# A change to a kernel

A Trainium2 kernel in Tile for eight cores. Each change is traced through the code before it is run; then its result is given, and at the end why.

## The inputs

From the reference program:

~~~python
kernel_name = 'mk_flamingo_gated_d1_seqx_r2_091c78'
~~~

The reference program's inputs, by name, type and shape, before any split over the cores:

~~~text
x: bfloat16 [16, 256, 512]
ctx_1024: bfloat16 [16, 256, 512]
g_xattn: bfloat16 [1]
g_ffn: bfloat16 [1]
L0_xattn_Wq: bfloat16 [512, 512]
L0_xattn_Wk: bfloat16 [512, 512]
L0_xattn_Wv: bfloat16 [512, 512]
L0_xattn_Wo: bfloat16 [512, 512]
L0_xattn_bo: bfloat16 [512]
L0_ffn_router_w: bfloat16 [512, 8]
L0_ffn_w_gate: bfloat16 [8, 512, 256]
L0_ffn_w_up: bfloat16 [8, 512, 256]
L0_ffn_w_down: bfloat16 [8, 256, 512]
L0_ffn_ws_gate: bfloat16 [512, 512]
L0_ffn_ws_up: bfloat16 [512, 512]
L0_ffn_ws_down: bfloat16 [512, 512]
~~~

## The kernel

This version passes the check below.

~~~python
from concourse import mybir, bass
from concourse.libnrt import PhysicalAddress, get_dma_mask_from_physical, logical_to_physical_core_id
from concourse.masks import make_identity
BF = mybir.dt.bfloat16
F32 = mybir.dt.float32
AF = mybir.ActivationFunctionType
ALU = mybir.AluOpType
AX = mybir.AxisListType
SCALE = float(1.0 / (32.0 ** 0.5))
NEG = -1.0e30
def input_shard_spec():
    cores = ("core_a", "core_b", "hbm")
    return {"x": (cores, None, None), "ctx_1024": (cores, None, None)}
def kernel(tc, ins, outs):
    nc = tc.nc
    x, ctx, out = ins["x"], ins["ctx_1024"], outs[0]
    from contextlib import ExitStack
    with ExitStack() as st:
        sb = st.enter_context(tc.sbuf_pool(name="sb", bufs=1))
        wk = st.enter_context(tc.sbuf_pool(name="wk", bufs=2))
        ps = st.enter_context(tc.psum_pool(name="ps", bufs=1))
        def bank(dtype=F32, shape=None, tag="m", bufs=2, name="m"):
            return ps.tile(shape or [128, 512], dtype, tag=tag, bufs=bufs, name=name)
        every = []
        PE = mybir.EngineType.PE
        warm = sb.tile([128, 512], BF, name="warm")
        nc.vector.memset(warm[:], 0.0)
        half = sb.tile([128, 4], F32, name="half")
        nc.vector.memset(half[:], -0.5)
        tdum = sb.tile([128, 1], F32, name="tdum")
        nc.scalar.activation(out=tdum[:], in_=half[:, 0:1], func=AF.Exp)
        ident = sb.tile([128, 128], BF, name="ident")
        make_identity(nc, ident[:])
        maskU = sb.tile([128, 2, 128], BF, name="maskU")
        nc.gpsimd.memset(maskU[:], 0.0)
        nc.gpsimd.affine_select(
            out=maskU[:], in_=maskU[:], pattern=[[0, 2], [-1, 128]], compare_op=ALU.is_ge,
            fill=NEG, base=0, channel_multiplier=1,
        )
        xs = sb.tile([128, 4, 512], BF, name="xs")
        cT = [sb.tile([128, 4, 256], BF, name=f"cT{b}") for b in range(2)]
        xv = x.rearrange("b (t p) d -> p (b t) d", p=128)
        wkq = sb.tile([128, 8, 512], BF, name="wkq", tag="big0")
        wvo = sb.tile([128, 8, 512], BF, name="wvo", tag="big1")
        wT = {"k": wkq[:, 0:4, :], "q": wkq[:, 4:8, :], "v": wvo[:, 0:4, :], "o": wvo[:, 4:8, :]}
        wraw = {"q": sb.tile([128, 4, 512], BF, name="wraw", tag="cw0")[:]}
        gx = sb.tile([128, 2], BF, name="gx")
        bo = sb.tile([128, 512], BF, name="bo")
        rw = sb.tile([128, 4, 8], BF, name="rw")
        wsg = sb.tile([128, 4, 512], BF, name="wsg")
        wsu = sb.tile([128, 4, 512], BF, name="wsu")
        wsd = sb.tile([128, 4, 512], BF, name="wsd")
        cflat = ctx.rearrange("b t d -> (b t) d")
        qv = ins["L0_xattn_Wq"].rearrange("(a p) d -> p a d", p=128)
        nc.sync.dma_start(out=xs[:, 0, :], in_=xv[:, 0, :])
        nc.scalar.dma_start(out=xs[:, 1, :], in_=xv[:, 1, :])
        nc.sync.dma_start_transpose(out=wT["k"][:, :, 0:256], in_=ins["L0_xattn_Wk"][0:256, :])
        nc.sync.dma_start_transpose(out=cT[0][:], in_=cflat[0:256, :])
        nc.scalar.dma_start(out=wraw["q"][:, 0:2, :], in_=qv[:, 0:2, :])
        nc.sync.dma_start_transpose(out=wT["k"][:, :, 256:512], in_=ins["L0_xattn_Wk"][256:512, :])
        nc.scalar.dma_start(out=wraw["q"][:, 2:4, :], in_=qv[:, 2:4, :])
        nc.sync.dma_start_transpose(out=wT["v"], in_=ins["L0_xattn_Wv"][:, :])
        nc.scalar.dma_start(out=xs[:, 2:4, :], in_=xv[:, 2:4, :])
        nc.sync.dma_start_transpose(out=cT[1][:], in_=cflat[256:512, :])
        nc.sync.dma_start_transpose(out=wT["o"], in_=ins["L0_xattn_Wo"][:, :])
        nc.gpsimd.dma_start(out=gx[:, 0:1], in_=ins["g_xattn"].rearrange("(a o) -> a o", a=1).broadcast_to([128, 1]))
        nc.gpsimd.dma_start(out=gx[:, 1:2], in_=ins["g_ffn"].rearrange("(a o) -> a o", a=1).broadcast_to([128, 1]))
        nc.gpsimd.dma_start(out=rw[:], in_=ins["L0_ffn_router_w"].rearrange("(a p) e -> p a e", p=128))
        nc.gpsimd.dma_start(out=bo[:], in_=ins["L0_xattn_bo"].rearrange("(a o) -> a o", a=1).broadcast_to([128, 512]))
        nc.sync.dma_start(out=wsg[:], in_=ins["L0_ffn_ws_gate"].rearrange("(a p) f -> p a f", p=128))
        nc.sync.dma_start(out=wsu[:], in_=ins["L0_ffn_ws_up"].rearrange("(a p) f -> p a f", p=128))
        wg, wu, wd = [], [], []
        for e in range(8):
            g = sb.tile([128, 4, 256], BF, name=f"wg{e}")
            u = sb.tile([128, 4, 256], BF, name=f"wu{e}")
            wg.append(g)
            wu.append(u)
        def load_gu():
            for e in range(8):
                nc.sync.dma_start(out=wg[e][:], in_=ins["L0_ffn_w_gate"][e].rearrange("(a p) f -> p a f", p=128))
                yield 1
                nc.sync.dma_start(out=wu[e][:], in_=ins["L0_ffn_w_up"][e].rearrange("(a p) f -> p a f", p=128))
                yield 1
        gu_loads = load_gu()
        for _ in range(4):
            next(gu_loads)
        for e in range(0, 8, 2):
            wd.append(sb.tile([128, 2, 2, 512], BF, name=f"wd{e}"))
        def load_down():
            nc.gpsimd.dma_start(out=wsd[:], in_=ins["L0_ffn_ws_down"].rearrange("(a p) f -> p a f", p=128))
            for e2 in range(4):
                nc.gpsimd.dma_start(
                    out=wd[e2][:], in_=ins["L0_ffn_w_down"][2 * e2 : 2 * e2 + 2].rearrange("e (a p) d -> p e a d", p=128)
                )
        def evac(out_ap, in_ap, eng):
            if eng == "a":
                nc.scalar.copy(out=out_ap, in_=in_ap)
            else:
                nc.vector.tensor_copy(out=out_ap, in_=in_ap)
        def ln_stats(src, nt, name):
            mv = sb.tile([128, nt, 2], F32, name=f"mv{name}")
            for t in range(nt):
                bs = wk.tile([128, 6], F32, name="bs")
                nc.vector.bn_stats(out=bs[:], in_=src[:, t, :])
                nc.vector.bn_aggr(out=mv[:, t, :], in_=bs[:])
            rs = sb.tile([128, nt], F32, name=f"rs{name}")
            nc.vector.tensor_scalar(out=rs[:], in0=mv[:, :, 1], scalar1=1e-5, scalar2=None, op0=ALU.add)
            nc.gpsimd.tensor_tensor(out=rs[:], in0=rs[:], in1=half[:, 0:nt], op=ALU.pow)
            return mv, rs
        def ln_norm(src, nt, st_, dst):
            mv, rs = st_
            for t in range(nt):
                nc.vector.tensor_scalar(
                    out=dst[:, t, :], in0=src[:, t, :], scalar1=mv[:, t, 0:1], scalar2=rs[:, t : t + 1],
                    op0=ALU.subtract, op1=ALU.mult,
                )
        def transpose_tok(src, dst, eng, tag="m"):
            pt = bank(BF, [128, 4, 256], tag=tag)
            for kd in range(4):
                for t in range(2):
                    nc.tensor.transpose(pt[:, kd, t * 128 : (t + 1) * 128], src[:, t, kd * 128 : (kd + 1) * 128], ident[:])
            for q in range(2):
                evac(dst[q] if isinstance(dst[q], bass.AP) else dst[q][:], pt[:, 2 * q : 2 * q + 2, :], eng[q])
        def transpose_w(n, half_, tag, eng):
            pt = bank(BF, [128, 4, 256], tag=tag)
            for kd in range(4):
                for o in range(2):
                    nc.tensor.transpose(
                        pt[:, kd, o * 128 : (o + 1) * 128], wraw[n][:, 2 * half_ + o, kd * 128 : (kd + 1) * 128], ident[:]
                    )
            dst = wT[n][:, :, half_ * 256 : (half_ + 1) * 256]
            if eng == "b":
                evac(dst[:, 0:2, :], pt[:, 0:2, :], "v")
                evac(dst[:, 2:4, :], pt[:, 2:4, :], "a")
            else:
                evac(dst, pt[:], eng)
            yield 530
        xT = [[sb.tile([128, 2, 256], BF, name=f"xT{b}_{q}") for q in range(2)] for b in range(2)]
        heads = {}
        vA = [sb.tile([128, 2, 16, 33], BF, name=f"vA{b}") for b in range(2)]
        xn = sb.tile([128, 4, 512], BF, name="xn", tag="cw1")
        for b in range(2):
            nc.gpsimd.memset(vA[b][:, :, :, 32:33], 1.0)
        def proj_T(n, b, hp, eng, tag="m", split=False):
            n_og = 1 if split else 2
            for g0 in range(2 * hp, 2 * hp + 2, n_og):
                p = bank(F32, [128, n_og, 256], tag=tag)
                dst = sb.tile([128, n_og, 256], BF, name=f"{n}T{b}_{g0}")
                for o2 in range(n_og):
                    og = g0 + o2
                    for kd in range(4):
                        nc.tensor.matmul(
                            p[:, o2, :], lhsT=wT[n][:, kd, og * 128 : (og + 1) * 128],
                            rhs=cT[b][:, kd, :] if n == "k" else xT[b][kd // 2][:, kd % 2, :],
                            start=(kd == 0), stop=(kd == 3),
                        )
                    heads[n, b, og] = dst[:, o2, :]
                    if o2 < n_og - 1:
                        yield 525
                if n == "k":
                    evac(dst[:], p[:], eng)
                elif eng == "a":
                    nc.scalar.mul(out=dst[:], in_=p[:], mul=SCALE)
                else:
                    nc.vector.tensor_scalar(out=dst[:], in0=p[:], scalar1=SCALE, scalar2=None, op0=ALU.mult)
                yield 525
        def proj_v(b, t, eng, tag="m", h0=0, nh=16):
            p = bank(F32, [128, nh * 32], tag=tag)
            for kd in range(4):
                nc.tensor.matmul(
                    p[:], lhsT=cT[b][:, kd, t * 128 : (t + 1) * 128], rhs=wT["v"][:, kd, h0 * 32 : (h0 + nh) * 32],
                    start=(kd == 0), stop=(kd == 3),
                )
                if kd == 1:
                    yield 33 * nh
            evac(vA[b][:, t, h0 : h0 + nh, 0:32], p[:].rearrange("p (h d) -> p h d", h=nh), eng)
            yield 33 * nh
        def run(g):
            for _ in g:
                pass
        ysb = [sb.tile([128, 2, 512], BF, name=f"ysb{b}") for b in range(2)]
        def att_S(u):
            b, og, hf = u["id"]
            rs = (2 * hf, 2 * hf + 1)
            S = ps.tile([128, 2, 512], F32, tag="s", bufs=2, name="s")
            for i, r in enumerate(rs):
                nc.tensor.matmul(
                    S[:, i, :].rearrange("p (a k) -> p a k", a=4)[:, 0:3:2, :], lhsT=ident[:], rhs=maskU[:],
                    start=True, stop=False, skip_group_check=True,
                )
            for i, r in enumerate(rs):
                sl = slice(32 * r, 32 * r + 32)
                nc.tensor.matmul(
                    S[:, i, 0:128], lhsT=heads["q", b, og][sl, 0:128], rhs=heads["k", b, og][sl, 0:128],
                    start=False, stop=True, tile_position=(32 * r, 0), skip_group_check=True,
                )
            for i, r in enumerate(rs):
                sl = slice(32 * r, 32 * r + 32)
                nc.tensor.matmul(
                    S[:, i, 128:384], lhsT=heads["q", b, og][sl, 128:256], rhs=heads["k", b, og][sl, 0:256],
                    start=False, stop=True, tile_position=(32 * r, 0), skip_group_check=True,
                )
            m0 = wk.tile([128, 2], F32, name="m0", bufs=3)
            m1 = wk.tile([128, 2], F32, name="m1", bufs=3)
            nc.vector.tensor_reduce(out=m0[:], in_=S[:, :, 0:128], axis=AX.X, op=ALU.max, negate=True)
            nc.vector.tensor_reduce(out=m1[:], in_=S[:, :, 128:384], axis=AX.X, op=ALU.max, negate=True)
            E_ = wk.tile([128, 2, 384], BF, name="E_", bufs=4)
            for i in range(2):
                nc.scalar.activation(out=E_[:, i, 0:128], in_=S[:, i, 0:128], func=AF.Exp, bias=m0[:, i : i + 1])
            for i in range(2):
                nc.scalar.activation(out=E_[:, i, 128:384], in_=S[:, i, 128:384], func=AF.Exp, bias=m1[:, i : i + 1])
            u["E"] = E_
        def att_T(u, eng):
            u["P"] = wk.tile([128, 2, 384], BF, name="P", bufs=4)
            if eng == "dma":
                nc.sync.dma_start_transpose(
                    out=u["P"][:].rearrange("p h (c q) -> p (h c) q", c=3), in_=u["E"][:].rearrange("p h k -> p (h k)")
                )
                return
            pp = bank(BF, [128, 2, 384], tag="a")
            for i in range(2):
                for k3 in range(3):
                    nc.tensor.transpose(pp[:, i, k3 * 128 : (k3 + 1) * 128], u["E"][:, i, k3 * 128 : (k3 + 1) * 128], ident[:])
            evac(u["P"][:], pp[:], eng)
        def att_V(u):
            b, og, hf = u["id"]
            P = u["P"]
            Y = bank(F32, [128, 2, 2, 33], tag="a")
            for i in range(2):
                h = og * 4 + 2 * hf + i
                nc.tensor.matmul(Y[:, 0, i, :], lhsT=P[:, i, 0:128], rhs=vA[b][:, 0, h, :], start=True, stop=True)
                nc.tensor.matmul(Y[:, 1, i, :], lhsT=P[:, i, 128:256], rhs=vA[b][:, 0, h, :], start=True, stop=False)
                nc.tensor.matmul(Y[:, 1, i, :], lhsT=P[:, i, 256:384], rhs=vA[b][:, 1, h, :], start=False, stop=True)
            rc = wk.tile([128, 2, 2, 1], F32, name="rc", bufs=3)
            nc.vector.reciprocal(out=rc[:], in_=Y[:, :, :, 32:33])
            nc.vector.tensor_tensor(
                out=ysb[b][:, :, (og * 4 + 2 * hf) * 32 : (og * 4 + 2 * hf + 2) * 32].rearrange("p a (h d) -> p a h d", h=2),
                in0=Y[:, :, :, 0:32], in1=rc[:].broadcast_to([128, 2, 2, 32]), op=ALU.mult,
            )
        tg = sb.tile([128, 2], F32, name="tg")
        xb = sb.tile([128, 4, 512], F32, name="xb", tag="big2")
        tgbo = sb.tile([128, 512], F32, name="tgbo")
        yT = [sb.tile([128, 4, 256], BF, name=f"yT{b}") for b in range(2)]
        x2 = [sb.tile([128, 2, 512], F32, name=f"x2_{b}") for b in range(2)]
        x2n = [sb.tile([128, 2, 512], BF, name=f"x2n{b}") for b in range(2)]
        x2T = [sb.tile([128, 4, 256], BF, name=f"x2T{b}") for b in range(2)]
        wbc = [None, None]
        def post_steps(b):
            keep = {}
            def flip(src, dst):
                if b == 0:
                    transpose_tok(src, [dst[:, 0:2, :], dst[:, 2:4, :]], "aa" if dst is yT[b] else "vv", tag="m")
                else:
                    for t in range(2):
                        nc.sync.dma_start_transpose(out=dst[:, :, t * 128 : (t + 1) * 128], in_=src[:, t, :])
            def s0():
                flip(ysb[b], yT[b])
            def s1(t):
                p = bank(tag="ma"[b])
                for kd in range(4):
                    nc.tensor.matmul(
                        p[:], lhsT=yT[b][:, kd, t * 128 : (t + 1) * 128], rhs=wT["o"][:, kd, :],
                        start=(kd == 0), stop=(kd == 3),
                    )
                nc.vector.scalar_tensor_tensor(
                    out=x2[b][:, t, :], in0=p[:], scalar=tg[:, 0:1], in1=xb[:, 2 * b + t, :], op0=ALU.mult, op1=ALU.add
                )
                if t == 1:
                    keep["ln"] = ln_stats(x2[b], 2, f"f{b}")
            def s1b():
                ln_norm(x2[b], 2, keep["ln"], x2n[b])
            def s2():
                flip(x2n[b], x2T[b])
            wts = sb.tile([128, 2, 8], BF, name=f"wts{b}")
            def s3():
                lp = bank(F32, [128, 2, 8], tag="a")
                for t in range(2):
                    for kd in range(4):
                        nc.tensor.matmul(
                            lp[:, t, :], lhsT=x2T[b][:, kd, t * 128 : (t + 1) * 128], rhs=rw[:, kd, :],
                            start=(kd == 0), stop=(kd == 3),
                        )
                lg = sb.tile([128, 2, 8], F32, name=f"lg{b}")
                nc.vector.tensor_copy(out=lg[:], in_=lp[:])
                srt = sb.tile([128, 2, 8], F32, name=f"srt{b}")
                ew = sb.tile([128, 2, 8], F32, name=f"ew{b}")
                sm = sb.tile([128, 2], F32, name=f"sm{b}")
                for t in range(2):
                    nc.vector.max(out=srt[:, t, :], in_=lg[:, t, :])
                nm = sb.tile([128, 2], F32, name=f"nm{b}")
                nc.vector.tensor_scalar(out=nm[:], in0=srt[:, :, 0], scalar1=-1.0, scalar2=None, op0=ALU.mult)
                for t in range(2):
                    nc.scalar.activation(
                        out=ew[:, t, :], in_=lg[:, t, :], func=AF.Exp, bias=nm[:, t : t + 1], accum_out=sm[:, t : t + 1]
                    )
                keep.update(lg=lg, srt=srt, ew=ew, sm=sm)
            def s3b():
                lg, srt, ew, sm = keep["lg"], keep["srt"], keep["ew"], keep["sm"]
                rsm = sb.tile([128, 2], F32, name=f"rsm{b}")
                nc.vector.reciprocal(out=rsm[:], in_=sm[:])
                for t in range(2):
                    nc.vector.scalar_tensor_tensor(
                        out=ew[:, t, :], in0=lg[:, t, :], scalar=srt[:, t, 5:6], in1=ew[:, t, :], op0=ALU.is_ge, op1=ALU.mult
                    )
                    nc.vector.tensor_scalar(
                        out=wts[:, t, :], in0=ew[:, t, :], scalar1=rsm[:, t : t + 1], scalar2=None, op0=ALU.mult
                    )
                wbc[b] = sb.tile([128, 8, 256], BF, name=f"wbc{b}", tag=f"cw{b}")
            def s4(ep):
                p = bank(F32, [128, 2, 256], tag="a")
                for e2 in range(2):
                    for t in range(2):
                        nc.tensor.matmul(
                            p[:, e2, t * 128 : (t + 1) * 128],
                            lhsT=wts[:, t, ep * 2 + e2 : ep * 2 + e2 + 1].broadcast_to([128, 128]), rhs=ident[:],
                            start=True, stop=True,
                        )
                evac(wbc[b][:, ep * 2 : ep * 2 + 2, :], p[:], "va"[ep % 2])
            return s0, s1, s1b, s2, s3, s3b, s4
        hs = [sb.tile([128, 20, 256], BF, name=f"hs{b}", tag=f"big{3 + b}") for b in range(2)]
        def glu(b, k, tanh, own, pool_scale):
            wg_, wu_, f0, dst, e = (wsg, wsu, 256 * k, 2 * k, None) if k < 2 else (wg[k - 2], wu[k - 2], 0, 2 * k, k - 2)
            if own:
                g = bank(F32, [128, 2, 256])[:]
                u = bank(F32, [128, 2, 256])[:]
            else:
                gu = ps.tile([128, 2, 2, 256], F32, tag="s", bufs=2, name="s")
                g, u = gu[:, 0], gu[:, 1]
            def mm(w_, o, ft):
                fs = slice(f0 + ft * 128, f0 + (ft + 1) * 128)
                for kd in range(4):
                    nc.tensor.matmul(o[:, ft, :], lhsT=w_[:, kd, fs], rhs=x2T[b][:, kd, :], start=(kd == 0), stop=(kd == 3))
            s = wk.tile([128, 2, 256], BF, name="s_act", bufs=3)
            def act():
                if tanh:
                    th = wk.tile([128, 2, 256], F32, name="th", bufs=2)
                    nc.scalar.activation(out=th[:], in_=g, func=AF.Tanh, scale=0.5)
                    return th
                nc.scalar.activation(out=s[:], in_=g, func=AF.Silu)
            mm(wg_, g, 0)
            yield 525
            mm(wg_, g, 1)
            if own:
                th = act()
            yield 525
            mm(wu_, u, 0)
            yield 525
            mm(wu_, u, 1)
            if not own:
                th = act()
            if tanh:
                nc.vector.scalar_tensor_tensor(out=s[:], in0=th[:], scalar=1.0, in1=g, op0=ALU.add, op1=ALU.mult)
            sc = 0.5
            h = hs[b][:, dst : dst + 2, :] if e is None else wk.tile([128, 2, 256], BF, name="h", bufs=3)[:]
            if tanh:
                nc.vector.scalar_tensor_tensor(out=h, in0=u, scalar=sc, in1=s[:], op0=ALU.mult, op1=ALU.mult)
            else:
                nc.vector.tensor_tensor(out=h, in0=u, in1=s[:], op=ALU.mult)
            if e is not None:
                for ft in range(2):
                    (nc.gpsimd if pool_scale else nc.vector).tensor_tensor(
                        out=hs[b][:, dst + ft, :], in0=h[:, ft, :], in1=wbc[b][:, e, :], op=ALU.mult
                    )
            yield 525
        oc = [sb.tile([128, 512 if i < 3 else 256], BF, name=f"oc{i}") for i in range(5)]
        every.extend(sb.tile([128, 7, 512], BF, name=f"ev{c}", tag=f"big{c}") for c in range(3))
        PIECES = ((0, 0, 0, 512), (0, 1, 0, 512), (1, 0, 0, 512), (1, 1, 0, 256), (1, 1, 256, 256))
        def down(k):
            b, t, c0, n = PIECES[k]
            p = bank(F32, [128, n])
            ts_ = slice(t * 128, (t + 1) * 128)
            for j in range(20):
                rhs = wsd[:, j, c0 : c0 + n] if j < 4 else wd[(j - 4) // 4][:, (j - 4) // 2 % 2, (j - 4) % 2, c0 : c0 + n]
                nc.tensor.matmul(p[:], lhsT=hs[b][:, j, ts_], rhs=rhs, start=(j == 0), stop=(j == 19))
                if j % 2 == 1 and j < 19:
                    yield n
            nc.vector.scalar_tensor_tensor(
                out=oc[k][:], in0=p[:], scalar=tg[:, 1:2], in1=x2[b][:, t, c0 : c0 + n], op0=ALU.mult, op1=ALU.add
            )
            yield n
        def chain(*gs):
            for g in gs:
                yield from g
        def call(f, *a):
            f(*a)
            yield 500
        def pump(g, ns):
            while ns > 0:
                got = next(g, None)
                if got is None:
                    return
                ns -= got
        ET = mybir.EngineType
        mctx = tc.manual_schedule(engines={ET.PE, ET.DVE, ET.Activation, ET.Pool})
        mctx.__enter__()
        def heat(n):
            wps = bank()
            for _ in range(n):
                nc.tensor.matmul(wps[:], lhsT=warm[:, 0:128], rhs=warm[:], start=True, stop=True)
        heat(10)
        ln0 = ln_stats(xs[:, 0:2, :], 2, "1a")
        run(proj_T("k", 0, 0, "a"))
        run(transpose_w("q", 0, "m", "a"))
        ln_norm(xs[:, 0:2, :], 2, ln0, xn[:, 0:2, :])
        transpose_tok(xn[:, 0:2, :], xT[0], "vv", tag="m")
        run(proj_T("q", 0, 0, "v", split=True))
        run(transpose_w("q", 1, "a", "a"))
        units = [{"id": (b, og, hf)} for b in range(2) for og in range(4) for hf in range(2)]
        att_S(units[0])
        run(proj_T("k", 0, 1, "a"))
        run(proj_v(0, 0, "a"))
        ln1 = ln_stats(xs[:, 2:4, :], 2, "1b")
        nc.scalar.activation(out=tg[:], in_=gx[:], func=AF.Tanh)
        mctx.__exit__(None, None, None)
        mctx = tc.manual_schedule(engines={ET.PE, ET.Pool, ET.SP})
        mctx.__enter__()
        att_S(units[1])
        run(proj_v(0, 1, "a"))
        fill = chain(
            proj_T("q", 0, 1, "v"), proj_T("k", 1, 0, "a"), call(transpose_tok, xn[:, 2:4, :], xT[1], "vv"),
            proj_T("q", 1, 0, "a"),
        )
        fill2 = chain(proj_v(1, 0, "a"), proj_v(1, 1, "a"), proj_T("k", 1, 1, "a"), proj_T("q", 1, 1, "a"))
        p0 = post_steps(0)
        p1 = post_steps(1)
        moe0 = chain(*[glu(0, k, True, k < 4, True) for k in range(10)])
        BY_PE = (0, 1, 7)
        for i in range(18):
            if i == 6:
                run(fill)
            if i == 10:
                run(fill2)
            if i < 16:
                att_T(units[i], "va"[i % 2] if i in BY_PE else "dma")
            if 4 <= i < 16:
                next(gu_loads, None)
            if i == 2:
                ln_norm(xs[:, 2:4, :], 2, ln1, xn[:, 2:4, :])
            if i + 2 < 16:
                att_S(units[i + 2])
            if i < 6:
                pump(fill, 350)
            elif i in (8, 9):
                pump(fill2, 1050)
            elif i >= 12:
                pump(moe0, 700)
            if i - 1 in BY_PE and i != 8:
                att_V(units[i - 1])
            if i >= 2 and i - 2 not in BY_PE:
                att_V(units[i - 2])
            if i == 0:
                nc.gpsimd.tensor_scalar(out=tgbo[:], in0=bo[:], scalar1=tg[:, 0:1], scalar2=None, op0=ALU.mult)
                for t in range(4):
                    nc.gpsimd.tensor_tensor(out=xb[:, t, :], in0=xs[:, t, :], in1=tgbo[:], op=ALU.add)
            if i < 6:
                pump(fill, 350)
            elif i == 6:
                pump(fill2, 1050)
            elif i == 7:
                pump(fill2, 1050)
                att_V(units[7])
            elif i == 8:
                p0[0]()
            elif i == 9:
                p0[1](0)
                p0[1](1)
            elif i == 10:
                heat(7)
                p0[2]()
            elif i == 11:
                p0[3]()
            elif i == 12:
                p0[4]()
                pump(moe0, 700)
            elif i == 13:
                p0[5]()
                pump(moe0, 700)
            elif i in (14, 15):
                p0[6](2 * (i - 14))
                pump(moe0, 350)
                p0[6](2 * (i - 14) + 1)
                pump(moe0, 350)
            else:
                pump(moe0, 700)
        p1[0]()
        load_down()
        pump(moe0, 4200)
        p1[1](0)
        p1[1](1)
        rest = chain(moe0, down(0), down(1))
        pump(rest, 5200)
        p1[2]()
        p1[3]()
        pump(rest, 4200)
        p1[4]()
        pump(rest, 1050)
        p1[5]()
        pump(rest, 1050)
        for ep in range(4):
            p1[6](ep)
            pump(rest, 500)
        run(rest)
        moe1 = chain(*[glu(1, k, False, False, False) for k in range(10)])
        ov = out.rearrange("(r b) (t p) d -> b t p r d", b=2, t=2)
        every.extend(sb.tile([128, 7, 256], BF, name=f"ev{c}") for c in (3, 4))
        with tc.collective(replica_groups=[list(range(8))], shared_outs=[e[:] for e in every], sems=4) as cc:
            def phys(arm, rank):
                first = arm.logical - arm.logical % 8
                return logical_to_physical_core_id(first + rank, arm.node_id_4, trn_type="TRN2")
            def piece(k, r0, r1):
                b, t, c0, n = PIECES[k]
                return ov[b, t][:, r0:r1, c0 : c0 + n]
            def ship(sem, ks):
                for k in ks:
                    nc.scalar.dma_start(out=piece(k, 0, 1), in_=oc[k][:])
                dsts = [every[k][:] for k in ks]
                for arm in tc.SwitchCoreId([ET.Pool, ET.SP], n=256):
                    rank = arm.logical % 8
                    root = phys(arm, 0)
                    if rank == 0:
                        cc.wait_entry_barrier(synchronizes=dsts)
                        total = sum(
                            bin(get_dma_mask_from_physical(phys(arm, r), root)).count("1") for r in range(1, 8)
                        )
                        cc.wait_inc(cc.sems[sem], total * len(ks), acquire=dsts)
                        for k in ks:
                            nc.sync.dma_start(out=piece(k, 1, 8), in_=every[k][:])
                    else:
                        pa = PhysicalAddress.from_phys(root, node_id=arm.node_id_4)
                        for k in ks:
                            cc.remote_dma(
                                every[k][:, rank - 1, :], oc[k][:], remote_sem=cc.sems[sem],
                                pid=pa.pnc, routing_id=pa.rid,
                                dma_engine_mask=get_dma_mask_from_physical(int(arm.pa.phys), root),
                            )
            pump(moe1, 4200)
            ship(0, [0, 1])
            run(moe1)
            run(down(2))
            ship(1, [2])
            run(down(3))
            ship(2, [3])
            run(down(4))
            ship(3, [4])
        mctx.__exit__(None, None, None)
~~~

## The check

Each version is built for the chip and then run in the instruction-level simulator with its race detector on. The run must end, and the outputs must be finite and agree with the reference within bounds. A version can fail by a data race, a semaphore race, a deadlock, NaN or inf, wrong values, a read of memory that it has not written, or a refusal by the build. The simulator fills memory that was never written with NaN and refuses most reads of bytes that still belong to an earlier tile. Tile gives a tile its slot at its first write; tiles of one tag take their slots in the order in which the code first writes them, while other ready work may be reordered; a deadlock over slots is found when the kernel is built.

## Change 1, to the kernel above

~~~diff
--- before.py
+++ after.py
@@ -144,7 +144,10 @@
         def proj_T(n, b, hp, eng, tag="m", split=False):
             n_og = 1 if split else 2
             for g0 in range(2 * hp, 2 * hp + 2, n_og):
-                p = bank(F32, [128, n_og, 256], tag=tag)
+                if tag == "s":
+                    p = ps.tile([128, 2, 2, 256], F32, tag="s", bufs=3, name="s")[:, 0]
+                else:
+                    p = bank(F32, [128, n_og, 256])[:]
                 dst = sb.tile([128, n_og, 256], BF, name=f"{n}T{b}_{g0}")
                 for o2 in range(n_og):
                     og = g0 + o2
@@ -158,11 +161,11 @@
                     if o2 < n_og - 1:
                         yield 525
                 if n == "k":
-                    evac(dst[:], p[:], eng)
+                    evac(dst[:], p, eng)
                 elif eng == "a":
-                    nc.scalar.mul(out=dst[:], in_=p[:], mul=SCALE)
+                    nc.scalar.mul(out=dst[:], in_=p, mul=SCALE)
                 else:
-                    nc.vector.tensor_scalar(out=dst[:], in0=p[:], scalar1=SCALE, scalar2=None, op0=ALU.mult)
+                    nc.vector.tensor_scalar(out=dst[:], in0=p, scalar1=SCALE, scalar2=None, op0=ALU.mult)
                 yield 525
         def proj_v(b, t, eng, tag="m", h0=0, nh=16):
             p = bank(F32, [128, nh * 32], tag=tag)
@@ -182,7 +185,7 @@
         def att_S(u):
             b, og, hf = u["id"]
             rs = (2 * hf, 2 * hf + 1)
-            S = ps.tile([128, 2, 512], F32, tag="s", bufs=2, name="s")
+            S = ps.tile([128, 2, 512], F32, tag="s", bufs=3, name="s")
             for i, r in enumerate(rs):
                 nc.tensor.matmul(
                     S[:, i, :].rearrange("p (a k) -> p a k", a=4)[:, 0:3:2, :], lhsT=ident[:], rhs=maskU[:],
@@ -217,7 +220,7 @@
                     out=u["P"][:].rearrange("p h (c q) -> p (h c) q", c=3), in_=u["E"][:].rearrange("p h k -> p (h k)")
                 )
                 return
-            pp = bank(BF, [128, 2, 384], tag="a")
+            pp = bank(BF, [128, 2, 384])
             for i in range(2):
                 for k3 in range(3):
                     nc.tensor.transpose(pp[:, i, k3 * 128 : (k3 + 1) * 128], u["E"][:, i, k3 * 128 : (k3 + 1) * 128], ident[:])
@@ -225,7 +228,7 @@
         def att_V(u):
             b, og, hf = u["id"]
             P = u["P"]
-            Y = bank(F32, [128, 2, 2, 33], tag="a")
+            Y = bank(F32, [128, 2, 2, 33])
             for i in range(2):
                 h = og * 4 + 2 * hf + i
                 nc.tensor.matmul(Y[:, 0, i, :], lhsT=P[:, i, 0:128], rhs=vA[b][:, 0, h, :], start=True, stop=True)
@@ -256,7 +259,7 @@
             def s0():
                 flip(ysb[b], yT[b])
             def s1(t):
-                p = bank(tag="ma"[b])
+                p = bank(tag="m")
                 for kd in range(4):
                     nc.tensor.matmul(
                         p[:], lhsT=yT[b][:, kd, t * 128 : (t + 1) * 128], rhs=wT["o"][:, kd, :],
@@ -273,7 +276,7 @@
                 flip(x2n[b], x2T[b])
             wts = sb.tile([128, 2, 8], BF, name=f"wts{b}")
             def s3():
-                lp = bank(F32, [128, 2, 8], tag="a")
+                lp = bank(F32, [128, 2, 8])
                 for t in range(2):
                     for kd in range(4):
                         nc.tensor.matmul(
@@ -307,7 +310,7 @@
                     )
                 wbc[b] = sb.tile([128, 8, 256], BF, name=f"wbc{b}", tag=f"cw{b}")
             def s4(ep):
-                p = bank(F32, [128, 2, 256], tag="a")
+                p = bank(F32, [128, 2, 256])
                 for e2 in range(2):
                     for t in range(2):
                         nc.tensor.matmul(
@@ -324,7 +327,7 @@
                 g = bank(F32, [128, 2, 256])[:]
                 u = bank(F32, [128, 2, 256])[:]
             else:
-                gu = ps.tile([128, 2, 2, 256], F32, tag="s", bufs=2, name="s")
+                gu = ps.tile([128, 2, 2, 256], F32, tag="s", bufs=3, name="s")
                 g, u = gu[:, 0], gu[:, 1]
             def mm(w_, o, ft):
                 fs = slice(f0 + ft * 128, f0 + (ft + 1) * 128)
@@ -399,89 +402,83 @@
                 nc.tensor.matmul(wps[:], lhsT=warm[:, 0:128], rhs=warm[:], start=True, stop=True)
         heat(10)
         ln0 = ln_stats(xs[:, 0:2, :], 2, "1a")
-        run(proj_T("k", 0, 0, "a"))
         run(transpose_w("q", 0, "m", "a"))
         ln_norm(xs[:, 0:2, :], 2, ln0, xn[:, 0:2, :])
         transpose_tok(xn[:, 0:2, :], xT[0], "vv", tag="m")
+        heat(2)
+        run(proj_T("k", 0, 0, "a", tag="s"))
         run(proj_T("q", 0, 0, "v", split=True))
-        run(transpose_w("q", 1, "a", "a"))
         units = [{"id": (b, og, hf)} for b in range(2) for og in range(4) for hf in range(2)]
         att_S(units[0])
+        att_S(units[1])
+        run(transpose_w("q", 1, "m", "a"))
         run(proj_T("k", 0, 1, "a"))
-        run(proj_v(0, 0, "a"))
         ln1 = ln_stats(xs[:, 2:4, :], 2, "1b")
-        nc.scalar.activation(out=tg[:], in_=gx[:], func=AF.Tanh)
         mctx.__exit__(None, None, None)
         mctx = tc.manual_schedule(engines={ET.PE, ET.Pool, ET.SP})
         mctx.__enter__()
-        att_S(units[1])
-        run(proj_v(0, 1, "a"))
-        fill = chain(
-            proj_T("q", 0, 1, "v"), proj_T("k", 1, 0, "a"), call(transpose_tok, xn[:, 2:4, :], xT[1], "vv"),
-            proj_T("q", 1, 0, "a"),
-        )
-        fill2 = chain(proj_v(1, 0, "a"), proj_v(1, 1, "a"), proj_T("k", 1, 1, "a"), proj_T("q", 1, 1, "a"))
+        nc.scalar.activation(out=tg[:], in_=gx[:], func=AF.Tanh)
+        att_S(units[2])
         p0 = post_steps(0)
         p1 = post_steps(1)
-        moe0 = chain(*[glu(0, k, True, k < 4, True) for k in range(10)])
+        OWN = 6
+        blocks = [glu(0, k, True, k < OWN, True) for k in range(10)]
+        moe0 = chain(*blocks[OWN:])
         BY_PE = (0, 1, 7)
         for i in range(18):
-            if i == 6:
-                run(fill)
-            if i == 10:
-                run(fill2)
             if i < 16:
                 att_T(units[i], "va"[i % 2] if i in BY_PE else "dma")
             if 4 <= i < 16:
                 next(gu_loads, None)
-            if i == 2:
+            if i == 1:
+                run(proj_v(0, 1, "v"))
+                run(proj_T("q", 0, 1, "v"))
+            if i + 3 < 16:
+                att_S(units[i + 3])
+            if i == 0:
+                run(proj_v(0, 0, "v"))
+                nc.gpsimd.tensor_scalar(out=tgbo[:], in0=bo[:], scalar1=tg[:, 0:1], scalar2=None, op0=ALU.mult)
+                for t in range(4):
+                    nc.gpsimd.tensor_tensor(out=xb[:, t, :], in0=xs[:, t, :], in1=tgbo[:], op=ALU.add)
+            elif i == 2:
                 ln_norm(xs[:, 2:4, :], 2, ln1, xn[:, 2:4, :])
-            if i + 2 < 16:
-                att_S(units[i + 2])
-            if i < 6:
-                pump(fill, 350)
-            elif i in (8, 9):
-                pump(fill2, 1050)
-            elif i >= 12:
-                pump(moe0, 700)
-            if i - 1 in BY_PE and i != 8:
+                run(proj_T("k", 1, 0, "a"))
+            elif i == 3:
+                transpose_tok(xn[:, 2:4, :], xT[1], "vv")
+            elif i == 4:
+                run(proj_T("q", 1, 0, "a"))
+            elif i == 5:
+                run(proj_v(1, 0, "a"))
+            elif i == 6:
+                run(proj_v(1, 1, "a"))
+            elif i == 7:
+                run(proj_T("k", 1, 1, "a"))
+            elif i == 8:
+                run(proj_T("q", 1, 1, "a"))
+            if i - 1 in BY_PE:
                 att_V(units[i - 1])
             if i >= 2 and i - 2 not in BY_PE:
                 att_V(units[i - 2])
-            if i == 0:
-                nc.gpsimd.tensor_scalar(out=tgbo[:], in0=bo[:], scalar1=tg[:, 0:1], scalar2=None, op0=ALU.mult)
-                for t in range(4):
-                    nc.gpsimd.tensor_tensor(out=xb[:, t, :], in0=xs[:, t, :], in1=tgbo[:], op=ALU.add)
-            if i < 6:
-                pump(fill, 350)
-            elif i == 6:
-                pump(fill2, 1050)
-            elif i == 7:
-                pump(fill2, 1050)
-                att_V(units[7])
-            elif i == 8:
+            if i == 8:
                 p0[0]()
             elif i == 9:
                 p0[1](0)
                 p0[1](1)
             elif i == 10:
-                heat(7)
+                heat(5)
+            elif i == 11:
                 p0[2]()
-            elif i == 11:
-                p0[3]()
-            elif i == 12:
-                p0[4]()
-                pump(moe0, 700)
-            elif i == 13:
-                p0[5]()
-                pump(moe0, 700)
-            elif i in (14, 15):
-                p0[6](2 * (i - 14))
-                pump(moe0, 350)
-                p0[6](2 * (i - 14) + 1)
-                pump(moe0, 350)
-            else:
-                pump(moe0, 700)
+            elif i >= 12:
+                if i == 12:
+                    p0[3]()
+                elif i == 13:
+                    p0[5]()
+                elif i in (14, 15):
+                    p0[6](2 * (i - 14))
+                    p0[6](2 * (i - 14) + 1)
+                run(blocks[i - 12])
+                if i == 12:
+                    p0[4]()
         p1[0]()
         load_down()
         pump(moe0, 4200)
~~~

### Trace

1. Hunks in diff order.
 - `proj_T`: `p` becomes an AP. With `tag == "s"` it is half of a two-bank "s" tile, otherwise a "m" bank; the evacuations read `p`.
 - `att_S`, `glu`: "s" goes from 2 to 3 buffers.
 - `att_T`, `att_V`, `s1`, `s3`, `s4`: tag "a" becomes "m".
 - Prologue: `transpose_w`/`transpose_tok` come before the k projection, which now takes "s"; `att_S(units[1])` moves up; `proj_v` and the `tg` activation move out.
 - Loop: three units of lookahead, projections run whole, the block list has `OWN = 6`, and `att_V(units[7])` moves to trip 8.

2. PSUM space. An "s" tile is 2×512×4 = 4096 bytes, two banks; three of them make six. "m" has two buffers of one bank. Is any "a" left? `transpose_w("q", 1, "m", "a")` passes "a" only as the engine; `transpose_tok`, `proj_v`, `heat` and `down` use the default "m"; `proj_T` no longer forwards its tag. So 6+2 = 8 banks, which is all the PSUM skill page gives. All three "s" sites say `bufs=3`.

3. Shapes of the new `p`. `ps.tile([128, 2, 2, 256])[:, 0]` is [128,2,256], one bank. The call with `tag="s"` has split False, so `n_og` is 2 and `p[:, o2, :]` is 256 fp32 columns. With `split=True`, `p` is [128,1,256], matching `dst`. Each `o2` group ends with `kd == 3` before the next `start`, so the bank-wide clearing of written-bits cuts no open group. ScalarE and VectorE may read PSUM.

4. Prologue operands. `transpose_w("q", 0)` fills `wT["q"]` columns 0:256, all that og 0 and 1 read. `xT[0]` comes from `transpose_tok` before `proj_T("q", 0, 0)`. Units 0 and 1 are (0,0,0) and (0,0,1) and need og 0 only; both k and q for og 0,1 precede them. `att_S(units[2])` is (0,1,0): og 1, present.

5. "s" slots in the prologue: the k projection takes one, S0 and S1 the others. S2 needs the k projection's slot, released by its ScalarE copy, issued before the exponentials in that manual order. PE there runs k, q, S0, S1, `transpose_w`, k(0,1), with DVE and ACT in the same code order, so nothing waits on a later instruction.

6. Heads in the loop, by `att_S(units[i + 3])`. Trip 0: unit 3, og 1. Trip 1: unit 4, og 2; q(0,1) runs just before it and k(0,1) is in the prologue. Trip 5: unit 8, b=1 og 0; k(1,0) came at trip 2, `xT[1]` at 3, q(1,0) at 4. Trip 9: unit 12, og 2; k(1,1) at 7, q(1,1) at 8. Trip 12: unit 15. `xn[:, 2:4]` is written at trip 2, ahead of its transposes at trip 3. The dictionary always holds its key.

7. Does lookahead 3 overrun a ring? `E_` has 4 buffers: `att_S(i+3)` reuses the slot of unit i-1, whose `att_T` was issued a trip earlier. `P` has 4: P(i) reuses P(i-4), read by `att_V` no later than trip i-2. S(i+3) reuses S(i), freed by maxima and exponentials that need nothing later on PE. `m0`/`m1` wait only for exponentials three units back.

8. `att_V` and `vA`. Unit 0 is read at trip 1, after `proj_v(0, 0)` at trip 0 and `proj_v(0, 1)` early in trip 1. Unit 1 goes at trip 2, units 2 to 6 at trips 4 to 8. Is unit 7 lost or doubled? `if i - 1 in BY_PE` takes it at trip 8, and `i - 2 not in BY_PE` skips it at 9. `p0[0]()` follows in trip 8, so all of `ysb[0]` is written. `vA[1]` is complete at trip 6; unit 8 is consumed at trip 10.

9. `tg` and `xb`. `nc.scalar.activation(out=tg[:]...` still precedes `tgbo` in the code, and Tile tracks that dependency although ACT is no longer in manual order. `xb` is read by `p0[1]` at trip 9.

10. MoE order. `p0[1]` at 9 stores `keep["ln"]`; `p0[2]` at 11; `p0[3]` at 12 writes `x2T[0]` before `run(blocks[0])`; `p0[4]` follows in trip 12, `p0[5]` at 13 creates `wbc[0]`. Blocks 0 and 1 have `e` None. Block 2 at trip 14 reads expert 0, after `p0[6](0)` and `(1)` filled experts 0..3. Trip 15 fills 4..7; block 3 reads expert 1, trips 16 and 17 experts 2 and 3, and `blocks[6:]` experts 4..7. The 12 `next(gu_loads)` plus the initial 4 give all 16 loads.

11. "m" with two slots: does an own block deadlock? `g` and `u` take both, but each block runs whole. The preceding "m" users, such as `Y`, `pt`, `lp` and s4's `p`, are freed by DVE or ACT work that depends on earlier PE work. No generator is left half open in the loop.

12. After the loop "m" is shared with `down`. `pump(moe0, 4200)` spends 8 yields of 525: blocks 6 and 7, on "s". `p1[1]` then has both "m" slots. `pump(rest, 5200)`: 4200 finishes blocks 8 and 9, two 512 yields open `down(0)`. `pump(rest, 4200)` takes 9 yields: `down(0)` has 10, so 8 finish it and one opens `down(1)`. `p1[4]` now takes `lp` in the other slot, after `down(0)`'s final DVE read.

13. Then 3+3 yields bring `down(1)` to 7. `p1[6](0)` takes a "m" tile while `down(1)` is open, `(1)` does at 8 and `(2)` at 9; the next yield closes it. Is that a slot deadlock? Strict rotation would hand `p1[6](0)` the slot of `down(1)`, whose last matmul stands later on PE. Tile allocates from a pool of free slots, however: `lp` is freed by the copy into `lg`, and each s4 tile by its `evac`, so the same free slot serves in turn. At most two "m" tiles are live.

14. Bank conflicts. Row-tiled matmuls of one `att_S` write `S[:, 0]` and `S[:, 1]`, separate banks; S0 and S1 back to back occupy different slots. The Trainium skill's PSUM page warns of different row tiles of one tiling mode in one bank, which does not arise within one `att_S`. Reuse across engines is ordered by tile release.

15. `wbc0` shares "cw0" with `wraw`; the last `wraw` read is `transpose_w("q", 1)` in the prologue, far ahead of trip 14. `wbc1` follows `xn`, last read at trip 3.

16. Weighing. No missing writer, illegal operand or overrun ring was found. The riskiest new access is s4's "m" bank beside an open `down(1)`, closed by the `evac(wbc[b]...)` release and free-pool allocation. The forecast is a pass, with a slot deadlock as the remaining doubt.

Verdict before the run: it passes the check (chance of passing: 82 in 100).

### Result

The version passed the check.

## Why change 1 passed

A near version read memory that it had not written, or went out of bounds:

~~~text
concourse.bass_interp.WorkerFailure: Worker process crashed during simulation: 1 (exit code 1), 2 (exit code 1), 3 (exit code 1), 4 (exit code 1), 5 (exit code 1), 6 (exit code 1), 7 (exit code 1), 8 (exit code 1)
Worker 1 raised RuntimeError: Attempt to read data for sbuf tensor wbc0_971 (id: 180) accessed memory that's potentially conflicting with
- wraw_124 (line 46, id: 16)
(The other workers' errors are in this exception's `raised`, and on stderr.)
~~~

From that version to this one:

~~~diff
--- before.py
+++ after.py
@@ -472,7 +472,4 @@
                 if i == 12:
                     p0[3]()
-                run(blocks[i - 12])
-                if i == 12:
-                    p0[4]()
                 elif i == 13:
                     p0[5]()
@@ -480,4 +477,7 @@
                     p0[6](2 * (i - 14))
                     p0[6](2 * (i - 14) + 1)
+                run(blocks[i - 12])
+                if i == 12:
+                    p0[4]()
         p1[0]()
         load_down()
~~~

The easiest place to break is trip 14, where the first routed expert is multiplied by its gate weight. `run(blocks[i - 12])` runs `blocks[2]`, so `e` is 0 and the block reads `wbc[b][:, e, :]` as `in1`. Those bytes are written only by `evac(wbc[b][:, ep * 2 : ep * 2 + 2, :], ...)` in `s4`.

In the passing version `p0[6](2 * (i - 14))` and the call after it stand before `run(blocks[i - 12])`, so experts 0 to 3 are filled first. Trip 15 fills 4 to 7, and every later block finds its expert.

The near version ran the block ahead of the `p0[6]` calls in the same trip. `p0[5]()` at trip 13 had made the tile `wbc0`, so the name existed, but nothing had written it. Its tag `cw0` is shared with `wraw`, and the message names exactly this pair: a read of `wbc0_971` over memory of `wraw_124`. `blocks[0]` and `blocks[1]` were harmless there, since their `e` is `None`.

The deciding rule is that Tile gives a slot at the first write and the simulator refuses most reads of bytes still belonging to an earlier tile. It comes from the check's text, and the message shows it applied. Creating a tile does not count as writing it.

On a chip. No chip run of this version is shown, and a pass in the simulator leaves that open.

The trace in hindsight. The forecast was right. Step 10 decided it: "Block 2 at trip 14 reads expert 0, after `p0[6](0)` and `(1)` filled experts 0..3." That is the order the near version lacked. Step 15 supplied the shared tag `cw0`.

The yield counts recount the same: `down(0)` has 10 yields, `down(1)` stands at 7 before the first `p1[6]` and closes after the third.

Step 16 ranked an "m" bank of `s4` as the riskiest access, while the near version broke at the `wbc` read closed in step 10. Step 13 rested on the builder taking any free slot; the pass settles that this program builds without a slot deadlock, but does not isolate that allocation rule.

To carry over. When loop steps are regrouped so that a consumer and its producers share one trip, check within that trip that the write to each slice stands before the read. A tile object created earlier, on a reused tag, does not mean its bytes were written.
